# A change to a kernel

A Trainium2 kernel in raw Bass. Each change is traced through the code before it is run; then its result is given, and at the end why.

## The inputs

From the reference program:

~~~python
kernel_name = 'mk_metaformer_d2_conv_nhwc768_r4_4c4161'
~~~

The reference program's inputs, by name, type and shape:

~~~text
x: float32 [8, 16, 16, 192]
L0_conv_qkv_w: float32 [576, 192]
L0_conv_qkv_b: float32 [576]
L0_conv_proj_w: float32 [192, 192]
L0_conv_proj_b: float32 [192]
L0_conv_rel_pos_h: float32 [27, 16]
L0_conv_rel_pos_w: float32 [27, 16]
L0_ffn_in_weight: float32 [768, 192]
L0_ffn_in_bias: float32 [768]
L0_ffn_out_weight: float32 [768, 192]
L1_conv_w1: complex64 [4, 48, 48]
L1_conv_b1: complex64 [4, 48]
L1_conv_w2: complex64 [4, 48, 48]
L1_conv_b2: complex64 [4, 48]
L1_conv_Wb: float32 [192, 192]
L1_conv_bb: float32 [192]
L1_ffn_gate_w: float32 [8, 192]
L1_ffn_w1: float32 [8, 192, 768]
L1_ffn_b1: float32 [8, 768]
L1_ffn_w2: float32 [8, 768, 192]
L1_ffn_b2: float32 [8, 192]
~~~

## The kernel

This version passes the check below. Parts that the changes do not touch are left out, as marked.

~~~python
from contextlib import ExitStack
import concourse.bass as bass
from concourse import mybir
F32 = mybir.dt.float32
BF16 = mybir.dt.bfloat16
I32 = mybir.dt.int32
ALU = mybir.AluOpType
ACT = mybir.ActivationFunctionType
X = mybir.AxisListType.X
ds = bass.ds
P = 128
NIMG = 8
SIDE = 16
TOK = SIDE * SIDE
NTOK = NIMG * TOK
NT = NTOK // P
D = 192
C = 96
WS = 14
WIN = WS * WS
NH = 12
HD = 16
NPAIR = NH // 2
MAINC = WS * SIDE
EDGE = TOK - WIN
PAD0 = P
PAD1 = WIN - PAD0
KBLK = TOK + PAD1
KCOLS = PAD0 + NIMG * KBLK
HALF = 64
KROWS = HALF + 48
# ... lines 32 to 35 left out
HT = HID // P
FREQ = SIDE * (SIDE // 2 + 1)
FT = FREQ // 2
NE = 8
NTILE = 39
CAP = NTOK + P
FREE = NE * CAP
# ... lines 43 to 48 stand in the diff
MAX_AHEAD = 10
MAX_AT = [range(a, b) for a, b in ((10, 12), (12, 14), (14, 16), (16, 18), (18, 20), (20, 20),
                                   (0, 2), (2, 5), (5, 8), (8, 10))]
MAX_BANKS = (0, 1, 7)
SCORE_BANKS = (2, 3, 4)
LINKS = 31
# ... lines 55 to 60 stand in the diff
        def sb(name, shape, dt=F32, stack=ctx):
            return stack.enter_context(nc.sbuf_tensor(name, shape, dt))
        def sem(name):
            return ctx.enter_context(nc.semaphore(name))
        def dram(name, shape, dt=F32):
            return nc.dram_tensor(name, shape, dt, kind="Internal").ap()
        ps = ctx.enter_context(nc.psum_tensor("ps", [P, 8, 512], F32))
        q_d = [dram(f"q_d{k}", (D, NTOK), dt) for k, dt in enumerate((F32, BF16))]
        k_d = [dram(f"k_d{k}", (D, KCOLS), dt) for k, dt in enumerate((F32, BF16))]
        rel_d = [[dram(f"rel{r}_d{k}", (NH * WS, NTOK), dt) for r in "hw"] for k, dt in enumerate((F32, BF16))]
# ... lines 71 to 73 left out
        ident = sb("ident", [P, P])
        stat = sb("stat", [P, NT, 6])
        mv = sb("mv", [P, NT, 2])
        rstd = sb("rstd", [P, NT])
# ... lines 78 to 83 stand in the diff
        ka = sb("ka", [KROWS, 2, KCOLS], stack=att)
        kb = sb("kb", [KROWS, 2, KCOLS], BF16, stack=att)
        negm = sb("negm", [P, 2, 32], stack=att)
        nege = sb("nege", [P, 2, 8], stack=att)
# ... lines 88 to 109 stand in the diff
        ot = sb("ot", [P, 2, 512], stack=att)
        ott = sb("ott", [P, 512], stack=att)
        onr = sb("onr", [P, 512], stack=att)
# ... lines 113 to 186 left out
        carry4 = down("carry4", [1, 1])
# ... lines 188 to 197 stand in the diff
                 "a_x a_xf a_p1 a_y1 a_p2 a_y2 a_out moe_in xz "
                 "n_stat n_aggr n_var n_sd n_inv g_n g_t g_xt g_ps gchain g_exp g_both g_col g_rank g_run g_slot g_tab sc0 sc1 "
# ... lines 200 to 220 stand in the diff
                    copy(out_[:, :, 4 * WS * j:4 * WS * (j + 1)].rearrange("p b (r w) -> p r b w", r=4),
                         rows[:, :, 0:n].rearrange("p r (b w) -> p r b w", b=NIMG), "relh_ok")
                    copy(out_[:, :, MAINC + 8 * j:MAINC + 8 * (j + 1)].rearrange("p b (r w) -> p r b w", r=4),
                         rows[:, :, n:P].rearrange("p r (b w) -> p r b w", b=NIMG), "relh_ok")
                else:
                    cols = bank.rearrange("p (r b h) -> p r b h", r=4, b=NIMG)
                    full = out_[:, :, 0:MAINC].rearrange("p b (h w) -> p w b h", w=WS)
                    if j < 3:
                        copy(full[:, 4 * j:4 * j + 4], cols, "relw_ok")
# ... lines 230 to 237 stand in the diff
            return slice(e * HALF, e * HALF + AUG)
# ... lines 239 to 243 left out
        def _(sp):
            for name in from_one:
                sp.sem_inc(s[name], 1)
            def tokens(j):
                sp.dma_start(x[:, 4 * j:4 * j + 4, :], a["xp"].rearrange("t p d -> p t d")[:, 4 * j:4 * j + 4, :]
# ... lines 249 to 291 stand in the diff
                    r = e * HALF
                    sq = s[("lb" if low else "lf") + str(n)]
                    if queries_keys:
                        sp.dma_start(Q[r:r + HD, n, :], q_d[low][ds(HD * e + 2 * HD * p, HD), :]).then_inc(sq, 16)
                        sp.dma_start(K[r:r + HD, n, :], k_d[low][ds(HD * e + 2 * HD * p, HD), :]).then_inc(sq, 16)
                    if positions:
                        for kind in range(2):
                            sp.dma_start(Q[r + HD + WS * kind:r + HD + WS * (kind + 1), n, :],
                                         rel_d[low][kind][ds(WS * e + 2 * WS * p, WS), :]).then_inc(sq, 16)
            def max_rows(p, n):
                sp.wait_ge(s["m_row_ok"], 2 * p + 2)
                for e in range(2):
                    r = e * HALF + AUG - 1
                    row = qa[r:r + 1, n, :].rearrange("o (b t) -> o b t", b=NIMG)[:, :, 0:WIN]
                    sp.dma_start(row, mrow[8 * e:8 * e + 8, n, :]).then_inc(s["m_in"], 16)
                    row = qa[r:r + 1, n, :].rearrange("o (bp par t) -> o bp par t", bp=NIMG // 2, par=2)
# ... lines 308 to 338 stand in the diff
                    for e in range(2):
                        r = HALF * par + 32 * e
                        src = ot[r:r + HD, :, :].rearrange("p k t -> p (k t)").rearrange("p (bp t) -> p bp t", bp=4)
                        if to_dram:
                            dst = o_d[HD * e + 2 * HD * p:HD * e + 2 * HD * p + HD, :]
                        else:
                            first = HD * e + 2 * HD * p - C
# ... lines 346 to 424 left out
        def _(pool):
            done = [0]
            def alone(ins):
# ... lines 428 to 453 stand in the diff
            def late_op(ins):
                ins.then_inc(s["ones_ok"], 1)
# ... lines 456 to 462 stand in the diff
            late_op(nc.gpsimd.memset(xnp[:, :, :, BLK:], 1.0))
            nc.gpsimd.dma_start(wproj[0:C], a["wproj"][0:C]).then_inc(s["w2_in"], 16)
            nc.gpsimd.dma_start(wproj[C:C + 1], a["wproj"][C:C + 1]).then_inc(s["w2_in"], 16)
            for dst, name in ((wb, "wb"), (win, "win"), (wout, "wout"), (dft, "dft"), (idft, "idft"), (ab1, "ab1")):
                nc.gpsimd.dma_start(dst[:], a[name]).then_inc(s["w2_in"], 16)
            nc.gpsimd.dma_start(aw1[:], a["aw1"]).then_inc(s["w2_in"], 16)
            nc.gpsimd.dma_start(aw2[:], a["aw2"]).then_inc(s["w2_in"], 16)
            pool.wait_ge(s["w2_in"], 16 * 10)
# ... lines 471 to 518 left out
        def _(act):
            def copy(dst, src, done):
                nc.scalar.activation(dst, src, ACT.Copy).then_inc(s[done], 1)
# ... lines 522 to 525 left out
            act.wait_ge(s["spare_ok"], 1)
            prepare(ACT.Sqrt)
            parts = [0]
            def deviation(lo, hi):
# ... lines 530 to 559 stand in the diff
                        turn_max(p + 1, 1 - n)
                    act.wait_ge(s["t_ps"], 20 * p + tu + 1)
                    if tu < 4:
                        dst, src = pte[:, tu % 2, tu // 2, :], ps[:, SCORE_BANKS[tu % 3], 0:NIMG * EDGE]
                    else:
                        dst, src = pt[:, (tu - 4) % 8, :], ps[0:98, SCORE_BANKS[tu % 3], 0:2 * WIN]
                    nc.scalar.activation(dst, src, ACT.Exp).then_inc(s["t_exp"], 1)
            def turn_max(p, n):
                act.wait_ge(s["m_turned"], p + 1)
                nc.scalar.activation(mrow[:, n, :], ps[0:16, MAX_BANKS[2], 0:WIN], ACT.Copy).then_inc(s["m_row_ok"], 1)
# ... lines 570 to 577 stand in the diff
            exps(NPAIR - 2, 0, True)
            exps(NPAIR - 1, 1, False)
            def turned_tokens(group):
                act.wait_ge(s["t4"], 1 + group + 1)
                for c in range(2):
                    copy(xt[:, c, :], ps[:, c, :], "xt4_ok")
            def turned_hidden(group):
                act.wait_ge(s["t4"], 1 + group + 1)
# ... lines 586 to 676 left out
        def _(dve):
# ... lines 678 to 696 left out
            nc.vector.memset(spare[:], 1.0).then_inc(s["spare_ok"], 1)
# ... lines 698 to 704 left out
            def normal_image(u, t):
# ... lines 706 to 757 stand in the diff
                    e, b = mu % 2, mu // 2
                    dst = negm[0:98, n, 8 * e + b:8 * e + b + 17:16]
                    src = ps[0:98, MAX_BANKS[mu % 3], 0:2 * WIN].rearrange("p (q k) -> p q k", q=2)
                else:
                    e, hb = mu % 2, (mu - 16) // 2
                    dst = nege[:, n, 4 * e + 2 * hb:4 * e + 2 * hb + 2]
                    src = ps[:, MAX_BANKS[mu % 3], :].rearrange("p (q k) -> p q k", q=2)
                nc.vector.tensor_reduce(dst, src, X, ALU.max, negate=True).then_inc(s["m_red"], 1)
# ... lines 766 to 785 left out
            def pair(p, n):
# ... lines 787 to 793 left out
                for mu in range(MAX_AHEAD):
                    if p + 2 < NPAIR:
                        maxima(p + 2, n, mu)
# ... lines 797 to 807 stand in the diff
                pair(p, p % 2)
# ... lines 809 to 812 left out
            def onto_residual(t, bank, made, group_tile=None):
                xi = x[:, ds(t, 2), :]
                nc.vector.tensor_tensor(xi, xi, ps[:, bank, 0:2 * D].rearrange("p (k d) -> p k d", k=2), ALU.add
                                        ).then_inc(s["res"], 1)
# ... lines 817 to 1098 left out
        def _(pe):
            mm = nc.tensor.matmul
            def two(dst, lhs, rhs):
# ... lines 1102 to 1167 stand in the diff
                                      start=True, stop=True)
                        elif i < WS:
                            last = mm(dst, table, qi[:, :, i:MAINC:WS], start=True, stop=True)
# ... lines 1171 to 1178 stand in the diff
                    pe.wait_ge(s["m_row_ok"], 2 * p)
                if mu >= 3:
                    pe.wait_ge(s["m_red"], 20 * p + mu - 2)
# ... lines 1182 to 1261 left out
            def pair(p, n):
                first = p == 0
                for j in range(10):
# ... lines 1265 to 1270 left out
                    for mu in mus[:2]:
                        max_unit(whose, buf, mu)
# ... lines 1273 to 1279 stand in the diff
                    for mu in mus[2:]:
                        max_unit(whose, buf, mu)
# ... lines 1282 to 1299 stand in the diff
                pair(p, p % 2)
# ... lines 1301 to 1522 left out
def constants():
# ... lines 1524 to 1527 left out
    kconst = np.zeros((32, KCOLS), np.float32)
    def put(col, kh, kw, pens):
        kconst[kh, col] = 1
# ... lines 1531 to 1533 left out
        kconst[31, col] = 1
# ... lines 1535 to 1546 left out
    qconst = np.zeros((4, NIMG, TOK), np.float32)
    for i in range(3):
        qconst[i][:, win == i + 1] = BIG
    qconst = qconst.reshape(4, NTOK)
# ... lines 1551 to 1561 left out
    free_rows[:, D] = NTOK + np.arange(P)
# ... lines 1563 to 1568 stand in the diff
        "rev": np.broadcast_to(np.arange(NE, 0, -1, dtype=np.float32), (P, 4, NE)),
# ... lines 1570 to 1580 left out
def chunked(w, bias=None):
    import numpy as np
    n = w.shape[1]
    out = np.zeros((C + (bias is not None), 2, n), np.float32)
    out[:C] = w.reshape(2, C, n).transpose(1, 0, 2)
    if bias is not None:
        out[C, 1] = bias
    return out
def packed(w, b):
    import numpy as np
    cols = w.reshape(D, HT, P)
# ... lines 1592 to 1597 stand in the diff
    out = np.zeros((n * r, n * c), blocks.dtype)
    for i in range(n):
        out[i * r:(i + 1) * r, i * c:(i + 1) * c] = blocks[i]
    return out
def layout(v):
    import numpy as np
# ... lines 1604 to 1614 stand in the diff
    for n in range(4):
        first = HALF * (n % 2)
# ... lines 1617 to 1626 left out
        for part in range(2):
# ... lines 1628 to 1653 left out
~~~

## The check

Each version is built for the chip and then run in the instruction-level simulator with its race detector on. The run must end, and the outputs must be finite and agree with the reference within bounds. A version can fail by a data race, a semaphore race, a deadlock, NaN or inf, wrong values, a read of memory that it has not written, or a refusal by the build. The simulator fills memory that was never written with NaN and refuses most reads of bytes that still belong to an earlier tile.

## Change 1, to the kernel above

~~~diff
--- before.py
+++ after.py
@@ -43,6 +43,8 @@
 GROUPS = NT // 4
 DX = D + 4
 XB = 4
+FULL_Q, FULL_K, FULL_B, HALF_QK, HALF_B, WV = 0, P, 2 * P, 2 * P + C + C, 3 * P + C + C, 3 * P + 4 * C
+WQKV = WV + 3 * D
 W1W = HT * P + HT // 2 * P + HT
 BIG = -1.0e30
 DOWN, UP = 122144, 181376
@@ -55,6 +57,11 @@
 EARLY = 9
 INVERT_AT = 2
 TURN_AT = 6
+REL_BANKS = ((0, 1, 7, 4), (5, 6, 2, 3), (4, 2, 3, 5), (6, 4, 2, 3))
+VALUE_BANKS = ((2, 3), (5, 6))
+LAST_VALUE_BANK = 4
+VALUES_AT = {1: 3, 4: 4, 7: 5}
+LAST_REL_AT = {10: 2, 15: 3}
 PRODUCT_AT = {3: 0, 4: 1, 6: 2, 8: 3}
 def metaformer(nc, a, out):
     with ExitStack() as ctx:
@@ -78,6 +85,7 @@
         spare = sb("spare", [1, 16])
         att = ExitStack()
         v_all = sb("v_all", [P, 2 * NIMG + NIMG + 1, D], stack=att)
+        bv = sb("bv", [P, D], stack=att)
         vp = sb("vp", [P, 2, 2 * NIMG + NIMG + 1, 2, 32], stack=att)
         qa = sb("qa", [KROWS, 2, NTOK], stack=att)
         qb = sb("qb", [KROWS, 2, NTOK], BF16, stack=att)
@@ -88,22 +96,20 @@
         mrow = sb("mrow", [16, 2, WIN], stack=att)
         erow = sb("erow", [8, 2, P], stack=att)
         pre = ExitStack()
-        qt = sb("qt", [C, 2, NTOK], stack=pre)
-        relh = sb("relh", [C, WS, 84], stack=pre)
-        relw = sb("relw", [C, WS, 84], stack=pre)
-        lowq = sb("lowq", [C, 2, NTOK], BF16, stack=pre)
-        rels = sb("rels", [84, 2, NTOK], stack=pre)
-        proj = ExitStack()
-        xn1 = sb("xn1", [P, 2, 2, D], stack=proj)
-        xt1 = sb("xt1", [C + 1, 2, 2, KBLK], stack=proj)
-        pad_x = sb("pad_x", [C + 1, 2, PAD0], stack=proj)
-        wqkv = sb("wqkv", [C + 1, 2, 3 * D], stack=proj)
-        kst = sb("kst", [C, 2, 2, KBLK], stack=proj)
-        kpad = sb("kpad", [C, 2, PAD0], stack=proj)
-        lowk = sb("lowk", [C, 2, 2, KBLK], BF16, stack=proj)
-        lowp = sb("lowp", [C, 2, PAD0], BF16, stack=proj)
-        proj.close()
-        lowr = sb("lowr", [84, 2, NTOK], BF16, stack=pre)
+        qt = sb("qt", [P, 2, NTOK], stack=pre)
+        lowq = sb("lowq", [P, 2, NTOK], BF16, stack=pre)
+        kst = sb("kst", [P, 2, 2, KBLK], stack=pre)
+        kpad = sb("kpad", [P, 2, PAD0], stack=pre)
+        lowk = sb("lowk", [P, 2, 2, KBLK], BF16, stack=pre)
+        lowp = sb("lowp", [P, 2, PAD0], BF16, stack=pre)
+        xn1 = sb("xn1", [P, 2, 2, D], stack=pre)
+        bqk = sb("bqk", [P, 6], stack=pre)
+        rel8 = sb("rel8", [P, 2, WS, 8 * WS], stack=pre)
+        rel4 = sb("rel4", [P, 2, WS, 4 * WS], stack=pre)
+        rels = sb("rels", [8 * WS, 2, NTOK], stack=pre)
+        xt1 = sb("xt1", [P, NIMG, 2, KBLK], stack=pre)
+        wqkv = sb("wqkv", [P, WQKV], stack=pre)
+        lowr = sb("lowr", [8 * WS, 2, NTOK], BF16, stack=pre)
         pre.close()
         pt = sb("pt", [98, 8, 2 * WIN], stack=att)
         pte = sb("pte", [P, 2, 2, NIMG * EDGE], stack=att)
@@ -188,10 +194,10 @@
         xtm = down("xtm", [C, 2, 512])
         xst = down("xst", [P, 2, 2, P])
         rows = [over_xh("rows0", [P, 4, DX])] + [ht_end(f"rows{k}", [P, 4, DX]) for k in (1, 2)] + [rows3]
-        names = ("spare_ok x_in0 x_in1 x_in2 x_in3 ident_in rel_in w1_in w2_in w3_in "
+        names = ("spare_ok x_in0 x_in1 x_in2 x_in3 ident_in b_in bv_in rel_in w1_in wv_in w2_in w3_in "
                  "stat_ok aggr_ok var_ok sd_ok rstd_ok ones_ok zero_ok "
-                 "n1 t1 xt1_ok q1_ps k1_ps v1_ps q1_ok k1_ok v1_ok k1_out0 k1_out1 q1_out kp_out "
-                 "rel_ps relh_ok relw_ok rel_out0 rel_out1 low_ok k1_low q1_low c_low0 c_low1 "
+                 "n1 t1 xt1_ok q1_ps k1_ps b1_ps v1_ps q1_ok k1_ok v1_ok k1_out0 k1_out1 q1_out kp_out "
+                 "rel_ps relh_ok relw_ok rel_out0 rel_out1 low_ok0 low_ok1 low_ok2 low_ok3 k1_low q1_low bks_ok pad_ok "
                  "const_in lb0 lb1 lf0 lf1 v_pair "
                  "m_ps m_red m_turned m_row_ok m_in t_ps t_exp pv o_zero o_tr o_rec o_nrm o_ok o_out o_last0 o_last1 "
                  "ao_in p_ps res n4 t4 xt4_ok h_ps h_ok f_ps "
@@ -200,21 +206,24 @@
                  "tchain free_in res_out0 res_out1 "
                  "xs_in0 xs_in1 xs_in2 xs_in3 e_t e_xt e_wc e_h e_g e_y e_yb e_place e_wd e_w e_ys added0 added1")
         s = {n: sem(n) for n in names.split()}
-        from_one = ("xt1_ok q1_ok k1_ok k1_low v1_ok t1 k1_out0 k1_out1 o_ok t_exp pv o_out res t4 f_ps "
+        from_one = ("o_ok t_exp pv o_out res t4 f_ps "
                     "a_x a_y2 a_out e_ys").split()
         block = ctx.enter_context(nc.Block())
         def rel_done(eng, r):
-            eng.wait_ge(s[("relh_ok", "relw_ok")[r % 2]], (8, 5)[r % 2] * (r // 2 + 1))
+            eng.wait_ge(s[("relh_ok", "relw_ok")[r % 2]], (8, 5, 16, 11)[r])
         def keys_stored(eng):
             for k in range(2):
-                eng.wait_ge(s[f"k1_out{k}"], 1 + 16 * 4 * (NIMG // 2))
+                eng.wait_ge(s[f"k1_out{k}"], 64 * (NIMG // 2))
             eng.wait_ge(s["kp_out"], 64)
+        def last_heads(i, keys=False):
+            first = HALF * ((i >= NIMG // 2) != keys)
+            return slice(first, first + HALF)
         def rel_copies(eng, copy, r):
             kind = r % 2
             out_ = rels[:, kind, :].rearrange("p (b t) -> p b t", b=NIMG)
             for j in range(4):
                 eng.wait_ge(s["rel_ps"], 4 * r + j + 1)
-                bank = ps[0:84, 4 * kind + j, :]
+                bank = ps[0:8 * WS, REL_BANKS[r][j], :]
                 if kind == 0:
                     rows = bank.rearrange("p (r x) -> p r x", r=4)
                     n = NIMG * WS
@@ -230,8 +239,29 @@
                     else:
                         copy(full[:, 12:14], cols[:, 0:2], "relw_ok")
                         copy(out_[:, :, MAINC:].rearrange("p b (h w) -> p w b h", w=2), cols[:, 2:4], "relw_ok")
-        def low_rows(n):
-            return (qb[:, n, :], qa[:, n, :]), (kb[:, n, :], ka[:, n, :])
+        def last_rel_copies(eng, copy, r):
+            kind = r % 2
+            eng.wait_ge(s[f"rel_out{kind}"], 32)
+            for j in range(4):
+                jj, g = j // 2, j % 2
+                out_ = rels[0:4 * WS, kind, g * NTOK // 2:(g + 1) * NTOK // 2].rearrange("p (b t) -> p b t", b=4)
+                eng.wait_ge(s["rel_ps"], 4 * r + j + 1)
+                bank = ps[0:4 * WS, REL_BANKS[r][j], :]
+                if kind == 0:
+                    rows = bank.rearrange("p (r x) -> p r x", r=8)
+                    n = 4 * WS
+                    copy(out_[:, :, 8 * WS * jj:8 * WS * (jj + 1)].rearrange("p b (r w) -> p r b w", r=8),
+                         rows[:, :, 0:n].rearrange("p r (b w) -> p r b w", b=4), "relh_ok")
+                    copy(out_[:, :, MAINC + 16 * jj:MAINC + 16 * (jj + 1)].rearrange("p b (r w) -> p r b w", r=8),
+                         rows[:, :, n:HALF].rearrange("p r (b w) -> p r b w", b=4), "relh_ok")
+                else:
+                    cols = bank.rearrange("p (r b h) -> p r b h", r=8, b=4)
+                    full = out_[:, :, 0:MAINC].rearrange("p b (h w) -> p w b h", w=WS)
+                    if jj == 0:
+                        copy(full[:, 0:8], cols, "relw_ok")
+                    else:
+                        copy(full[:, 8:14], cols[:, 0:6], "relw_ok")
+                        copy(out_[:, :, MAINC:].rearrange("p b (h w) -> p w b h", w=2), cols[:, 6:8], "relw_ok")
         def key_cols(b):
             return PAD0 + b * KBLK
         def head(e):
@@ -249,43 +279,33 @@
                              ).then_inc(s[f"x_in{j}"], 16)
             tokens(0)
             sp.dma_start(ident[:], a["ident"]).then_inc(s["ident_in"], 16)
-            sp.dma_start(wqkv[0:C], a["wqkv"][0:C]).then_inc(s["w1_in"], 16)
-            sp.dma_start(wqkv[C:C + 1], a["wqkv"][C:C + 1]).then_inc(s["w1_in"], 16)
+            sp.dma_start(wqkv[:, 0:WV], a["wqkv"][:, 0:WV]).then_inc(s["w1_in"], 16)
+            sp.dma_start(bqk[:, 0:4], a["bqk"]).then_inc(s["b_in"], 16)
             for j in range(1, 4):
                 tokens(j)
-            sp.dma_start(relh[:], a["relh"]).then_inc(s["rel_in"], 16)
-            sp.dma_start(relw[:], a["relw"]).then_inc(s["rel_in"], 16)
-            sp.wait_ge(s["zero_ok"], 8)
-            for n in range(2):
-                for e in range(2):
-                    sp.dma_start(qa[e * HALF + 44:e * HALF + 48, n, :], a["qconst"]).then_inc(s["const_in"], 16)
-                    sp.dma_start(ka[e * HALF + 16:e * HALF + 48, n, :], a["kconst"]).then_inc(s["const_in"], 16)
+            sp.dma_start(wqkv[:, WV:], a["wqkv"][:, WV:]).then_inc(s["wv_in"], 16)
+            sp.dma_start(bv[:], a["bv"].broadcast_to([P, D])).then_inc(s["bv_in"], 16)
+            sp.dma_start(rel8[:], a["rel8"]).then_inc(s["rel_in"], 16)
+            sp.dma_start(rel4[:], a["rel4"]).then_inc(s["rel_in"], 16)
+            sp.wait_ge(s["pad_ok"], 8)
+            for low, pad in enumerate((kpad, lowp)):
+                sp.dma_start(k_d[low][0:P, 0:PAD0], pad[:, 0, :]).then_inc(s["kp_out"], 16)
+                sp.dma_start(k_d[low][P:D, 0:PAD0], pad[0:HALF, 1, :]).then_inc(s["kp_out"], 16)
+            for i in range(NIMG):
+                u = i % 2
+                cols = slice(PAD0 + i * KBLK, PAD0 + (i + 1) * KBLK)
+                sp.wait_ge(s["k1_low"], 2 * i + 2)
+                for low, src in enumerate((kst, lowk)):
+                    sp.dma_start(k_d[low][0:P, cols], src[:, u, 0, :]).then_inc(s[f"k1_out{u}"], 16)
+                    sp.dma_start(k_d[low][P:D, cols], src[last_heads(i, True), u, 1, :]).then_inc(s[f"k1_out{u}"], 16)
             sp.dma_start(xs_d[FREE:, :], a["free_rows"]).then_inc(s["free_in"], 16)
-            with sp.Fori(0, NIMG // 2) as it:
-                for u in range(2):
-                    sp.wait_ge(s["k1_low"], 1 + 2 * it + u + 1)
-                    for gq in range(2):
-                        sp.dma_start(k_d[0][gq * C:(gq + 1) * C, ds(PAD0 + KBLK * u + it * (2 * KBLK), KBLK)],
-                                     kst[:, u, gq, :]).then_inc(s[f"k1_out{u}"], 16)
-                        sp.dma_start(k_d[1][gq * C:(gq + 1) * C, ds(PAD0 + KBLK * u + it * (2 * KBLK), KBLK)],
-                                     lowk[:, u, gq, :]).then_inc(s[f"k1_out{u}"], 16)
-            sp.wait_ge(s["q1_ok"], 1 + NIMG)
-            for gq in range(2):
-                sp.dma_start(q_d[0][gq * C:(gq + 1) * C, :], qt[:, gq, :]).then_inc(s["q1_out"], 16)
-            sp.wait_ge(s["q1_low"], 1)
-            for gq in range(2):
-                sp.dma_start(q_d[1][gq * C:(gq + 1) * C, :], lowq[:, gq, :]).then_inc(s["q1_out"], 16)
-            sp.wait_ge(s["k1_ok"], 1 + NIMG + 1)
-            sp.wait_ge(s["k1_low"], 1 + NIMG + 1)
-            for gq in range(2):
-                sp.dma_start(k_d[0][gq * C:(gq + 1) * C, 0:PAD0], kpad[:, gq, :]).then_inc(s["kp_out"], 16)
-                sp.dma_start(k_d[1][gq * C:(gq + 1) * C, 0:PAD0], lowp[:, gq, :]).then_inc(s["kp_out"], 16)
             def store_rels(r):
-                gq, kind = r // 2, r % 2
+                kind, rows = r % 2, (slice(0, 8 * WS), slice(8 * WS, 12 * WS))[r // 2]
+                n = rows.stop - rows.start
                 rel_done(sp, r)
-                sp.dma_start(rel_d[0][kind][gq * 84:(gq + 1) * 84, :], rels[:, kind, :]).then_inc(s[f"rel_out{kind}"], 16)
-                sp.wait_ge(s["low_ok"], r + 1)
-                sp.dma_start(rel_d[1][kind][gq * 84:(gq + 1) * 84, :], lowr[:, kind, :]).then_inc(s[f"rel_out{kind}"], 16)
+                sp.dma_start(rel_d[0][kind][rows, :], rels[0:n, kind, :]).then_inc(s[f"rel_out{kind}"], 16)
+                sp.wait_ge(s[f"low_ok{r}"], 1)
+                sp.dma_start(rel_d[1][kind][rows, :], lowr[0:n, kind, :]).then_inc(s[f"rel_out{kind}"], 16)
             def load_pair(p, n, low, queries_keys=True, positions=True):
                 Q, K = (qb, kb) if low else (qa, ka)
                 for e in range(2):
@@ -308,31 +328,29 @@
                     sp.dma_start(row[:, :, :, WIN:],
                                  erow[4 * e:4 * e + 4, n, :].rearrange("p (par t) -> p par t", par=2)[:, :, 4:]
                                  ).then_inc(s["m_in"], 16)
-            store_rels(0)
             keys_stored(sp)
-            sp.wait_ge(s["q1_out"], 64)
-            sp.wait_ge(s["c_low0"], 2)
-            sp.wait_ge(s["c_low1"], 2)
+            sp.wait_ge(s["q1_out"], 16 * 2 * NIMG)
             load_pair(0, 0, 1, positions=False)
             load_pair(0, 0, 0, positions=False)
-            sp.wait_ge(s["low_ok"], 2)
-            for e in range(2):
-                for kind in range(2):
+            for kind in range(2):
+                sp.wait_ge(s[f"low_ok{kind}"], 1)
+                for e in range(2):
                     first = e * HALF + HD + WS * kind
                     sp.dma_start(qb[first:first + WS, 0, :], lowr[WS * e:WS * e + WS, kind, :]
                                  ).then_inc(s["lb0"], 16)
+            store_rels(0)
             store_rels(1)
             for k in range(2):
                 sp.wait_ge(s[f"rel_out{k}"], 32)
+            load_pair(1, 1, 1)
             load_pair(0, 0, 0, queries_keys=False)
-            load_pair(1, 1, 1)
+            max_rows(0, 0)
             store_rels(2)
-            max_rows(0, 0)
             store_rels(3)
             load_pair(1, 1, 0)
+            load_pair(2, 0, 1)
             for k in range(2):
                 sp.wait_ge(s[f"rel_out{k}"], 64)
-            load_pair(2, 0, 1)
             def store_outputs(p, to_dram):
                 sp.wait_ge(s["o_ok"], 1 + 2 * p + 2)
                 for par in range(2):
@@ -428,26 +446,39 @@
                 ins.then_inc(s["zero_ok"], 1)
                 done[0] += 1
                 pool.wait_ge(s["zero_ok"], done[0])
-            alone(nc.gpsimd.memset(xt1[:], 0.0))
-            alone(nc.gpsimd.memset(pad_x[:], 0.0))
-            alone(nc.gpsimd.memset(xt1[C:C + 1, :, :, :], 1.0))
-            alone(nc.gpsimd.memset(pad_x[C:C + 1, :, :], 1.0))
+            alone(nc.gpsimd.memset(xt1[:, :, :, TOK:], 0.0))
+            alone(nc.gpsimd.memset(v_all[:, 3 * NIMG, :], 0.0))
             alone(nc.gpsimd.memset(vp[:, :, :, :, HD:], 1.0))
             for n in range(2):
-                alone(nc.gpsimd.memset(ka[:, n, :], 0.0))
-            alone(nc.gpsimd.memset(qa[:], 0.0))
-            pool.wait_ge(s["const_in"], 16 * 8)
-            for k, (dst, src) in enumerate(low_rows(0)):
-                nc.gpsimd.tensor_copy(dst, src).then_inc(s["c_low0"], 1)
-                pool.wait_ge(s["c_low0"], k + 1)
+                for e in range(2):
+                    nc.gpsimd.dma_start(qa[e * HALF + 44:e * HALF + 48, n, :], a["qconst"]).then_inc(s["const_in"], 16)
+                    nc.gpsimd.dma_start(ka[e * HALF + 16:e * HALF + 48, n, :], a["kconst"]).then_inc(s["const_in"], 16)
+                    nc.gpsimd.dma_start(qb[e * HALF + 44:e * HALF + 48, n, :], a["qconst_low"].bitcast(BF16)
+                                        ).then_inc(s["const_in"], 16)
+                    nc.gpsimd.dma_start(kb[e * HALF + 16:e * HALF + 48, n, :], a["kconst_low"].bitcast(BF16)
+                                        ).then_inc(s["const_in"], 16)
+            for i in range(0, NIMG, 2):
+                cols = slice(i * TOK, (i + 2) * TOK)
+                pool.wait_ge(s["q1_low"], 2 * i + 4)
+                for low, src in enumerate((qt, lowq)):
+                    nc.gpsimd.dma_start(q_d[low][0:P, cols], src[:, 0, cols]).then_inc(s["q1_out"], 16)
+                    nc.gpsimd.dma_start(q_d[low][P:D, cols], src[last_heads(i), 1, cols]).then_inc(s["q1_out"], 16)
             def values(p, nbuf):
                 for lo, hi, rows in ((0, 2 * NIMG, 98), (2 * NIMG, 3 * NIMG + 1, P)):
-                    nc.gpsimd.tensor_copy(
+                    nc.gpsimd.tensor_tensor(
                         vp[0:rows, nbuf, lo:hi, :, 0:HD],
-                        v_all[0:rows, lo:hi, ds(p * 32, 32)].rearrange("p k (e d) -> p k e d", e=2)
+                        v_all[0:rows, lo:hi, ds(p * 32, 32)].rearrange("p k (e d) -> p k e d", e=2),
+                        bv[0:rows, ds(p * 32, 32)].rearrange("p (e d) -> p e d", e=2).unsqueeze(1).broadcast_to(
+                            [rows, hi - lo, 2, HD]), ALU.add
                     ).then_inc(s["v_pair"], 1)
                     pool.wait_ge(s["v_pair"], p * 2 + (1 if lo == 0 else 2))
-            pool.wait_ge(s["v1_ok"], 1 + 2 * NIMG + 1)
+            for r in (2, 3):
+                rel_done(pool, r)
+                pool.wait_ge(s["lb0"], 128)
+                pool.wait_ge(s[f"rel_out{r % 2}"], 32)
+                nc.gpsimd.tensor_copy(lowr[0:4 * WS, r % 2, :], rels[0:4 * WS, r % 2, :]).then_inc(s[f"low_ok{r}"], 1)
+            pool.wait_ge(s["bv_in"], 16)
+            pool.wait_ge(s["v1_ok"], 2 * NIMG)
             values(0, 0)
             values(1, 1)
             lates = [0]
@@ -456,7 +487,7 @@
                 lates[0] += 1
                 pool.wait_ge(s["ones_ok"], lates[0])
             keys_stored(pool)
-            pool.wait_ge(s["q1_out"], 64)
+            pool.wait_ge(s["q1_out"], 16 * 2 * NIMG)
             for k in range(2):
                 pool.wait_ge(s[f"rel_out{k}"], 64)
             late_op(nc.gpsimd.memset(ao[C:C + 1, :, :], 1.0))
@@ -530,30 +561,39 @@
                 parts[0] += 1
                 act.wait_ge(s["var_ok"], parts[0])
                 nc.scalar.activation(rstd[:, lo:hi], rstd[:, lo:hi], ACT.Sqrt).then_inc(s["sd_ok"], 1)
-            act.wait_ge(s["zero_ok"], 4)
             deviation(0, 4)
-            def turned_image(i, u):
-                act.wait_ge(s["t1"], 1 + i + 1)
-                copy(xt1[0:C, u, :, 0:TOK], ps[0:C, u, :].rearrange("p (c t) -> p c t", c=2), "xt1_ok")
-            def queries(i, u, first):
+            def turned_image(i):
+                act.wait_ge(s["t1"], i + 1)
+                copy(xt1[:, i, :, 0:TOK], ps[:, i % 2, :].rearrange("p (c t) -> p c t", c=2), "xt1_ok")
+            def queries(i):
+                cols = slice(i * TOK, (i + 1) * TOK)
+                rows = last_heads(i)
                 act.wait_ge(s["q1_ps"], i + 1)
-                copy(qt[:, :, ds(first, TOK)], ps[0:C, 2, :].rearrange("p (g t) -> p g t", g=2), "q1_ok")
-            turned_image(0, 0)
+                nc.scalar.activation(qt[:, 0, cols], ps[:, 2 + 3 * (i % 2), 0:TOK], ACT.Identity, bias=bqk[:, 0:1]
+                                     ).then_inc(s["q1_ok"], 1)
+                act.wait_ge(s["b1_ps"], i + 1)
+                nc.scalar.activation(qt[rows, 1, cols], ps[rows, 3 + 3 * (i % 2), 0:TOK], ACT.Identity,
+                                     bias=bqk[rows, 1:2]).then_inc(s["q1_ok"], 1)
+                act.wait_ge(s["q1_ok"], 2 * i + 2)
+                copy(lowq[:, 0, cols], qt[:, 0, cols], "q1_low")
+                copy(lowq[rows, 1, cols], qt[rows, 1, cols], "q1_low")
+            act.wait_ge(s["b_in"], 16)
+            turned_image(0)
             deviation(4, NT)
-            with act.Fori(0, NIMG // 2 - 1) as it:
-                for u in range(2):
-                    turned_image(2 * it + u + 1, 1 - u)
-                    queries(2 * it + u, u, u * TOK + it * (2 * TOK))
-            turned_image(NIMG - 1, 1)
-            act.wait_ge(s["const_in"], 16 * 8)
-            low = low_rows(1)
-            copy(*low[0], "c_low1")
-            queries(NIMG - 2, 0, (NIMG - 2) * TOK)
-            copy(*low[1], "c_low1")
-            queries(NIMG - 1, 1, (NIMG - 1) * TOK)
-            act.wait_ge(s["q1_ok"], 1 + NIMG)
-            nc.scalar.activation(lowq[:], qt[:], ACT.Copy).then_inc(s["q1_low"], 1)
+            for i in range(NIMG):
+                if i + 1 < NIMG:
+                    turned_image(i + 1)
+                queries(i)
+            def image_values(i):
+                a_, b_ = VALUE_BANKS[i % 2]
+                act.wait_ge(s["v1_ps"], i + 1)
+                copy(v_all[:, 2 * NIMG + i, :], ps[:, LAST_VALUE_BANK, 0:D], "v1_ok")
+                copy(v_all[0:98, 2 * i:2 * i + 2, :], ps[0:98, a_:b_ + 1, 0:D], "v1_ok")
+            image_values(0)
             rel_copies(act, copy, 1)
+            for i in range(1, 6):
+                image_values(i)
+            last_rel_copies(act, copy, 3)
             def exps(p, n, more):
                 for tu in range(20):
                     if tu == 2 * TURN_AT and more:
@@ -570,8 +610,8 @@
                 nc.scalar.activation(erow[:, n, :], ps[0:8, MAX_BANKS[2], 2 * P:3 * P], ACT.Copy).then_inc(s["m_row_ok"], 1)
             prepare(ACT.Exp)
             turn_max(0, 0)
-            act.wait_ge(s["rel_out1"], 32)
-            rel_copies(act, copy, 3)
+            for i in (6, 7):
+                image_values(i)
             with act.Fori(0, NPAIR // 2 - 1) as it:
                 for n in range(2):
                     exps(2 * it + n, n, True)
@@ -706,52 +746,46 @@
                 for k in range(2):
                     normal(xn1[:, u, k:k + 1, :], t + k).then_inc(s["n1"], 1)
             normal_image(0, 0)
+            dve.wait_ge(s["b_in"], 16)
+            nc.vector.tensor_scalar(bqk[:, 4:6], bqk[:, 2:4], HD ** -0.5, None, ALU.mult).then_inc(s["bks_ok"], 1)
             normal_image(1, 2)
+            dve.wait_ge(s["bks_ok"], 1)
+            for q in range(2):
+                bias = bqk[:, 4 + q:5 + q]
+                nc.vector.tensor_copy(kpad[:, q, :], bias.broadcast_to([P, PAD0])).then_inc(s["pad_ok"], 1)
+                nc.vector.tensor_copy(lowp[:, q, :], bias.broadcast_to([P, PAD0])).then_inc(s["pad_ok"], 1)
+                for dst in (kst, lowk):
+                    nc.vector.tensor_copy(dst[:, :, q, TOK:], bias.unsqueeze(2).broadcast_to([P, 2, PAD1])
+                                          ).then_inc(s["pad_ok"], 1)
+            dve.wait_ge(s["pad_ok"], 8)
             for j in range(1, 4):
                 first_stats(j)
             variances(1, 4, NT, 1e-6)
             inv_std(4, NT)
-            def keys_values(i, u, outs, t2):
+            def keys(i, u):
+                rows = last_heads(i, True)
                 dve.wait_ge(s["k1_ps"], i + 1)
-                dve.wait_ge(s[f"k1_out{u}"], 1 + outs)
-                nc.vector.tensor_scalar(kst[:, u, :, :], ps[0:C, 3:5, 0:KBLK], HD ** -0.5, None, ALU.mult
-                                        ).then_inc(s["k1_ok"], 1)
-                dve.wait_ge(s["k1_ok"], 1 + i + 1)
-                nc.vector.tensor_copy(lowk[:, u], kst[:, u]).then_inc(s["k1_low"], 1)
-                dve.wait_ge(s["v1_ps"], t2 + 1)
-                nc.vector.tensor_copy(v_all[0:98, ds(t2, 2), :],
-                                      ps[0:98, 5, 0:2 * D].rearrange("p (k d) -> p k d", k=2)).then_inc(s["v1_ok"], 1)
-                dve.wait_ge(s["v1_ps"], t2 + 2)
-                nc.vector.tensor_copy(v_all[:, ds(i + 2 * NIMG, 1), :], ps[:, 6:7, 0:D]).then_inc(s["v1_ok"], 1)
-            with dve.Fori(0, NIMG // 2 - 1) as it:
-                for u in range(2):
-                    dve.wait_ge(s["t1"], 1 + 2 * it + u + 1)
-                    normal_image(u, it * 4 + 2 * u + 4)
-                    keys_values(2 * it + u, u, it * 64, it * 4 + 2 * u)
-            for i in (NIMG - 2, NIMG - 1):
-                keys_values(i, i % 2, 64 * (NIMG // 2 - 1), 2 * i)
-            dve.wait_ge(s["k1_ps"], NIMG + 1)
-            nc.vector.tensor_scalar(kpad[:], ps[0:C, 3, 0:2 * PAD0].rearrange("p (g t) -> p g t", g=2), HD ** -0.5, None,
-                                    ALU.mult).then_inc(s["k1_ok"], 1)
-            dve.wait_ge(s["k1_ok"], 1 + NIMG + 1)
-            nc.vector.tensor_copy(lowp[:], kpad[:]).then_inc(s["k1_low"], 1)
-            dve.wait_ge(s["v1_ps"], 2 * NIMG + 1)
-            nc.vector.tensor_copy(v_all[:, 3 * NIMG, :], ps[:, 5, 0:D]).then_inc(s["v1_ok"], 1)
+                if i >= 2:
+                    dve.wait_ge(s[f"k1_out{u}"], 64 * (i // 2))
+                nc.vector.tensor_scalar(kst[:, u, 0, 0:TOK], ps[:, 4 + 3 * u, 0:TOK], bqk[:, 2:3], HD ** -0.5,
+                                        ALU.add, ALU.mult).then_inc(s["k1_ok"], 1)
+                dve.wait_ge(s["b1_ps"], i + 1)
+                nc.vector.tensor_scalar(kst[rows, u, 1, 0:TOK], ps[rows, 3 + 3 * u, 0:TOK], bqk[rows, 3:4], HD ** -0.5,
+                                        ALU.add, ALU.mult).then_inc(s["k1_ok"], 1)
+                dve.wait_ge(s["k1_ok"], 2 * i + 2)
+                nc.vector.tensor_copy(lowk[:, u, 0, 0:TOK], kst[:, u, 0, 0:TOK]).then_inc(s["k1_low"], 1)
+                nc.vector.tensor_copy(lowk[rows, u, 1, 0:TOK], kst[rows, u, 1, 0:TOK]).then_inc(s["k1_low"], 1)
+            for i in range(NIMG):
+                if i + 2 < NIMG:
+                    dve.wait_ge(s["t1"], i + 1)
+                    normal_image(i % 2, 2 * i + 4)
+                keys(i, i % 2)
             def copy(dst, src, done):
                 nc.vector.tensor_copy(dst, src).then_inc(s[done], 1)
-            def relative(r):
-                if r % 2 == 0:
-                    if r >= 2:
-                        dve.wait_ge(s["rel_out0"], 32)
-                    rel_copies(dve, copy, r)
+            rel_copies(dve, copy, 0)
+            for r in range(2):
                 rel_done(dve, r)
-                if r >= 2:
-                    dve.wait_ge(s[f"rel_out{r % 2}"], 32)
-                if r >= 2:
-                    dve.wait_ge(s["lb0"], 128)
-                copy(lowr[:, r % 2, :], rels[:, r % 2, :], "low_ok")
-            for r in range(3):
-                relative(r)
+                copy(lowr[:, r, :], rels[:, r, :], f"low_ok{r}")
             def maxima(p, n, mu):
                 dve.wait_ge(s["m_ps"], 20 * p + mu + 1)
                 if mu < 16:
@@ -797,11 +831,12 @@
                     step = mu - MAX_AHEAD + 4
                     if step >= 0:
                         sums_out(p, 0, step)
-            nc.vector.memset(onr[:], 0.0).then_inc(s["o_zero"], 1)
             for mu in range(20):
                 maxima(0, 0, mu)
+                if LAST_REL_AT.get(mu) == 2:
+                    last_rel_copies(dve, copy, 2)
+            nc.vector.memset(onr[:], 0.0).then_inc(s["o_zero"], 1)
             dve.wait_ge(s["o_zero"], 1)
-            relative(3)
             for mu in range(MAX_AHEAD):
                 maxima(1, 1, mu)
             for p in range(NPAIR):
@@ -1102,66 +1137,70 @@
                 mm(dst, lhs(0)[0:C], rhs(0)[0:C], start=True, stop=False)
                 return mm(dst, lhs(1), rhs(1), start=False, stop=True)
             pe.wait_ge(s["ident_in"], 16)
-            pe.wait_ge(s["zero_ok"], 4)
-            def turn_image(i, u, first=False):
+            def turn_image(i):
                 pe.wait_ge(s["n1"], 2 * i + 2)
-                if not first:
-                    pe.wait_ge(s["xt1_ok"], i)
+                if i >= 2:
+                    pe.wait_ge(s["xt1_ok"], i - 1)
                 for k in range(2):
                     for c in range(2):
-                        last = nc.tensor.transpose(ps[0:C, u, c * TOK + k * P:c * TOK + (k + 1) * P],
-                                                   xn1[:, u, k, c * C:(c + 1) * C], ident[:])
+                        last = nc.tensor.transpose(ps[:, i % 2, c * TOK + k * P:c * TOK + (k + 1) * P],
+                                                   xn1[:, i % 2, k, HALF * c:HALF * c + P], ident[:])
                 last.then_inc(s["t1"], 1)
-            def project_image(i, u):
-                pe.wait_ge(s["xt1_ok"], 1 + i + 1)
-                pe.wait_ge(s["q1_ok"], 1 + i)
-                for gq in range(2):
-                    last = two(ps[0:C, 2, gq * TOK:(gq + 1) * TOK], lambda c: wqkv[:, c, gq * C:(gq + 1) * C],
-                               lambda c: xt1[:, u, c, 0:TOK])
-                last.then_inc(s["q1_ps"], 1)
-                pe.wait_ge(s["k1_ok"], 1 + i)
-                for gq in range(2):
-                    last = two(ps[0:C, 3 + gq, 0:KBLK], lambda c: wqkv[:, c, D + gq * C:D + (gq + 1) * C],
-                               lambda c: xt1[:, u, c, :])
-                last.then_inc(s["k1_ps"], 1)
-                pe.wait_ge(s["v1_ok"], 1 + 2 * i)
-                for k in range(2):
-                    last = two(ps[0:98, 5, k * D:(k + 1) * D], lambda c: xt1[:, u, c, 98 * k:98 * k + 98],
-                               lambda c: wqkv[:, c, 2 * D:])
+            def halves(q):
+                return slice(HALF * q, HALF * q + HALF)
+            def project_image(i):
+                pe.wait_ge(s["xt1_ok"], i + 1)
+                if i >= 2:
+                    pe.wait_ge(s["q1_ok"], 2 * (i - 1))
+                    pe.wait_ge(s["k1_ok"], 2 * (i - 1))
+                bank = 2 + 3 * (i % 2)
+                part = HALF * (i >= NIMG // 2)
+                xt_ = xt1[:, i, :, 0:TOK]
+                queries, both, keys = (ps[:, bank + m, 0:TOK] for m in range(3))
+                mm(queries, wqkv[:, FULL_Q:FULL_Q + P], xt_[:, 1], start=True, stop=False)
+                mm(keys, wqkv[:, FULL_K:FULL_K + P], xt_[:, 0], start=True, stop=False)
+                mm(both, wqkv[:, FULL_B + part:FULL_B + part + P], xt_[:, 1], start=True, stop=False)
+                mm(queries, wqkv[halves(0), HALF_QK:HALF_QK + P], xt_[halves(0), 0], start=False, stop=True
+                   ).then_inc(s["q1_ps"], 1)
+                mm(keys, wqkv[halves(1), HALF_QK:HALF_QK + P], xt_[halves(1), 1], start=False, stop=True
+                   ).then_inc(s["k1_ps"], 1)
+                mm(both, wqkv[halves(0), HALF_B + part:HALF_B + part + P], xt_[halves(0), 0], start=False, stop=True
+                   ).then_inc(s["b1_ps"], 1)
+            def image_values(i):
+                if i >= 2:
+                    pe.wait_ge(s["v1_ok"], 2 * (i - 1))
+                banks = VALUE_BANKS[i % 2]
+                out_ = [ps[0:98, banks[q], 0:D] for q in range(2)] + [ps[:, LAST_VALUE_BANK, 0:D]]
+                cols = [slice(98 * q, 98 * q + 98) for q in range(2)] + [slice(WIN, KBLK)]
+                for m, q in enumerate((0, 1, 0)):
+                    if m == 2:
+                        pe.wait_ge(s["v1_ok"], 2 * i)
+                    mm(out_[m], xt1[:, i, 1 - q, cols[m]], wqkv[:, WV + q * D:WV + (q + 1) * D], start=True, stop=False)
+                for m, q in enumerate((0, 1, 0)):
+                    last = mm(out_[m], xt1[halves(q), i, q, cols[m]], wqkv[halves(q), WV + 2 * D:WV + 3 * D],
+                              start=False, stop=True)
                 last.then_inc(s["v1_ps"], 1)
-                two(ps[:, 6, 0:D], lambda c: xt1[:, u, c, WIN:KBLK], lambda c: wqkv[:, c, 2 * D:]
-                    ).then_inc(s["v1_ps"], 1)
-            turn_image(0, 0, first=True)
-            pe.wait_ge(s["w1_in"], 32)
-            with pe.Fori(0, NIMG // 2 - 1) as it:
-                for u in range(2):
-                    turn_image(2 * it + u + 1, 1 - u)
-                    project_image(2 * it + u, u)
-            turn_image(NIMG - 1, 1)
-            for i in (NIMG - 2, NIMG - 1):
-                project_image(i, i % 2)
-            pe.wait_ge(s["k1_ok"], 1 + NIMG)
-            for gq in range(2):
-                last = two(ps[0:C, 3, gq * PAD0:(gq + 1) * PAD0], lambda c: wqkv[:, c, D + gq * C:D + (gq + 1) * C],
-                           lambda c: pad_x[:, c, :])
-            last.then_inc(s["k1_ps"], 1)
-            pe.wait_ge(s["v1_ok"], 1 + 2 * NIMG)
-            two(ps[:, 5, 0:D], lambda c: pad_x[:, c, :], lambda c: wqkv[:, c, 2 * D:]).then_inc(s["v1_ps"], 1)
-            pe.wait_ge(s["rel_in"], 32)
-            pe.wait_ge(s["q1_ok"], 1 + NIMG)
-            pe.wait_ge(s["k1_ok"], 1 + NIMG + 1)
-            pe.wait_ge(s["v1_ok"], 1 + 2 * NIMG + 1)
+            turn_image(0)
+            pe.wait_ge(s["w1_in"], 16)
+            for i in range(NIMG):
+                if i + 1 < NIMG:
+                    turn_image(i + 1)
+                project_image(i)
+            pe.wait_ge(s["zero_ok"], 1)
+            pe.wait_ge(s["wv_in"], 16)
+            pe.wait_ge(s["q1_ok"], 2 * (NIMG - 1))
+            pe.wait_ge(s["k1_ok"], 2 * (NIMG - 1))
+            image_values(0)
             def relative(r):
-                gq, kind = r // 2, r % 2
-                qi = qt[:, gq, :].rearrange("p (b t) -> p b t", b=NIMG)
+                kind = r % 2
+                qi = qt[:, 0, :].rearrange("p (b t) -> p b t", b=NIMG)
                 for j in range(4):
-                    bank = 4 * kind + j
-                    if r >= 2:
-                        rel_done(pe, r - 2)
+                    if (r, j) == (0, 3):
+                        pe.wait_ge(s["v1_ok"], 2)
                     for q in range(4):
                         i = 4 * j + q
-                        table = (relw if kind else relh)[:, i % WS, :]
-                        dst = ps[0:84, bank, q * P:(q + 1) * P]
+                        table = rel8[:, kind, i % WS, :]
+                        dst = ps[0:8 * WS, REL_BANKS[r][j], q * P:(q + 1) * P]
                         if kind == 0:
                             mm(dst[:, 0:NIMG * WS], table, qi[:, :, WS * i:WS * i + WS], start=True, stop=True)
                             last = mm(dst[:, NIMG * WS:P], table, qi[:, :, MAINC + 2 * i:MAINC + 2 * i + 2],
@@ -1171,8 +1210,34 @@
                         else:
                             last = mm(dst, table, qi[:, :, MAINC + i - WS:TOK:2], start=True, stop=True)
                     last.then_inc(s["rel_ps"], 1)
-            for r in range(3):
+            def last_relative(r):
+                kind = r % 2
+                for jj in range(2):
+                    for q in range(8):
+                        i = 8 * jj + q
+                        for g in range(2):
+                            table = rel4[halves(g), kind, i % WS, :]
+                            qi = qt[halves(g), 1, g * NTOK // 2:(g + 1) * NTOK // 2].rearrange("p (b t) -> p b t", b=4)
+                            dst = ps[0:4 * WS, REL_BANKS[r][2 * jj + g], q * HALF:(q + 1) * HALF]
+                            if kind == 0:
+                                mm(dst[:, 0:4 * WS], table, qi[:, :, WS * i:WS * i + WS], start=True, stop=True)
+                                last = mm(dst[:, 4 * WS:HALF], table, qi[:, :, MAINC + 2 * i:MAINC + 2 * i + 2],
+                                          start=True, stop=True)
+                            elif i < WS:
+                                last = mm(dst, table, qi[:, :, i:MAINC:WS], start=True, stop=True)
+                            else:
+                                last = mm(dst, table, qi[:, :, MAINC + i - WS:TOK:2], start=True, stop=True)
+                            if q == 7:
+                                last.then_inc(s["rel_ps"], 1)
+            pe.wait_ge(s["rel_in"], 32)
+            pe.wait_ge(s["q1_ok"], 2 * NIMG)
+            pe.wait_ge(s["k1_ok"], 2 * NIMG)
+            for r in range(2):
                 relative(r)
+            for r in range(2):
+                rel_done(pe, r)
+            image_values(1)
+            image_values(2)
             def max_unit(p, n, mu):
                 bank = MAX_BANKS[mu % 3]
                 if mu == 2:
@@ -1273,7 +1338,6 @@
                     if j == 0:
                         if not first:
                             product(p - 1, 1 - n, 4)
-                        pe.wait_ge(s["v_pair"], 2 * p + 2)
                         pe.wait_ge(s[f"lf{n}"], 128 * (p // 2 + 1))
                         pe.wait_ge(s["m_in"], 64 * p + 64)
                     score_units(p, n, j)
@@ -1282,18 +1346,27 @@
                     if j in PRODUCT_AT:
                         if PRODUCT_AT[j] == 0:
                             pe.wait_ge(s["o_tr"], 2 * p)
+                            pe.wait_ge(s["v_pair"], 2 * p + 2)
                         product(p, n, PRODUCT_AT[j])
-            pe.wait_ge(s["const_in"], 16 * 8)
+            rel_done(pe, 0)
+            pe.wait_ge(s["const_in"], 16 * 16)
             pe.wait_ge(s["lb0"], 128)
-            for r in (1, 2):
-                rel_done(pe, r)
             for mu in range(20):
                 max_unit(0, 0, mu)
+                if mu in VALUES_AT:
+                    image_values(VALUES_AT[mu])
+                if mu in LAST_REL_AT:
+                    r = LAST_REL_AT[mu]
+                    if r == 2:
+                        pe.wait_ge(s["v1_ok"], 12)
+                    else:
+                        rel_done(pe, 2)
+                    last_relative(r)
             max_turn(0, 0)
-            pe.wait_ge(s["m_row_ok"], 2)
-            relative(3)
+            rel_done(pe, 3)
+            for i in (6, 7):
+                image_values(i)
             pe.wait_ge(s["lb1"], 128)
-            rel_done(pe, 3)
             for mu in range(MAX_AHEAD):
                 max_unit(1, 1, mu)
             for p in range(NPAIR):
@@ -1563,6 +1636,7 @@
     return {
         "ident": np.eye(P, dtype=np.float32),
         "kconst": kconst, "qconst": qconst,
+        "kconst_low": low_words(kconst), "qconst_low": low_words(qconst),
         "dft": dft.reshape(2, P, 2 * FREQ).transpose(1, 0, 2),
         "idft": idft.reshape(2, FT, 2, TOK).transpose(1, 0, 2, 3),
         "tri": np.triu(np.ones((P, P), np.float32), 1),
@@ -1592,6 +1666,10 @@
     full = [cols[64:, m] if m % 2 == 0 else cols[:P, m] for m in range(HT)]
     half = [np.concatenate([cols[:64, m], cols[P:, m + 1]]) for m in range(0, HT, 2)]
     return np.concatenate(full + half + [b.reshape(HT, P).T], 1)
+def low_words(z):
+    import numpy as np
+    bits = (np.ascontiguousarray(z, np.float32).view(np.uint32) >> 16).astype(np.uint16)
+    return bits.view(np.int32)
 def diagonal(blocks):
     import numpy as np
     n, r, c = blocks.shape
@@ -1604,11 +1682,20 @@
     order = window_order()
     arr = dict(constants())
     arr["xp"] = v["x"].reshape(NIMG, TOK, D)[:, order].reshape(NT, P, D)
-    arr["wqkv"] = chunked(v["L0_conv_qkv_w"].T, v["L0_conv_qkv_b"])
+    wt, qkv_b = v["L0_conv_qkv_w"].T, v["L0_conv_qkv_b"]
+    wq, wk, wv = wt[:, 0:D], wt[:, D:2 * D], wt[:, 2 * D:]
+    both = np.concatenate([wq[:, P:], wk[:, P:], wq[:, P:]], 1)
+    arr["wqkv"] = np.concatenate(
+        [wq[64:, :P], wk[:P, :P], both[64:], np.concatenate([wq[:64, :P], wk[P:, :P]]),
+         np.concatenate([both[:64], np.zeros((64, D), np.float32)]),
+         wv[64:], wv[:P], np.concatenate([wv[:64], wv[P:]])], 1)
+    arr["bqk"] = np.stack([part for b in (qkv_b[0:D], qkv_b[D:2 * D]) for part in (b[:P], np.tile(b[P:], 2))], 1)
+    arr["bv"] = qkv_b[2 * D:].reshape(1, D)
     arr["wproj"] = chunked(v["L0_conv_proj_w"].T, v["L0_conv_proj_b"])
-    for name, key in (("relh", "L0_conv_rel_pos_h"), ("relw", "L0_conv_rel_pos_w")):
-        tab = v[key]
-        arr[name] = np.stack([diagonal(np.stack([tab[i + WS - 1 - np.arange(WS)].T] * 6)) for i in range(WS)], 1)
+    tabs = [[tab[i + WS - 1 - np.arange(WS)].T for i in range(WS)]
+            for tab in (v["L0_conv_rel_pos_h"], v["L0_conv_rel_pos_w"])]
+    arr["rel8"] = np.stack([np.stack([diagonal(np.stack([t] * 8)) for t in ts], 1) for ts in tabs], 1)
+    arr["rel4"] = np.stack([np.stack([np.tile(diagonal(np.stack([t] * 4)), (2, 1)) for t in ts], 1) for ts in tabs], 1)
     arr["win"] = packed(v["L0_ffn_in_weight"].T, v["L0_ffn_in_bias"])
     arr["wout"] = v["L0_ffn_out_weight"].reshape(HT, P, D).transpose(1, 0, 2)
     arr["wb"] = np.zeros((P, 2, D), np.float32)
~~~

### Trace

1. The diff in order.
 - Constants: weight offsets, `REL_BANKS`, `VALUE_BANKS`, `LAST_VALUE_BANK = 4`, and the schedules `VALUES_AT` and `LAST_REL_AT`.
 - SBUF: adds `bv`, widens `qt`/`lowq`/`kst`, gives `xt1` eight images, and adds `bqk`, `rel8`, `rel4`. `lowr` no longer reuses projection space.
 - Semaphores: adds `b_in bv_in wv_in b1_ps low_ok0..3 bks_ok pad_ok`. Seven projection semaphores and both `k1_out` lose their seed of 1.
 - SP: new loads, key stores, relative-position stores and their order.
 - Pool: smaller memsets, constant DMAs, q stores, `lowr` copies 2 and 3, bias added in `values`.
 - ACT: q with bias, values, relative copies 1 and 3.
 - DVE: k with bias, pads, relative copies 0 and 2, `onr` memset later.
 - PE: new projection, values and relative parts; the `v_pair` wait moves from `j == 0` to the first product.
 - Host: new weight packing and bf16 words.

2. Is the weight algebra complete? `xt1` chunk 0 holds channels 0..127 and chunk 1 holds 64..191. Queries use `wq[64:]` on chunk 1 plus `wq[:64]` on rows 0..63 of chunk 0. Keys use `wk[:P]` on chunk 0 plus `wk[P:]` on rows 64..127 of chunk 1. Offsets are 0, 128, 256, 448, 576, 768, with width 1344, matching the concatenation. For images 0..3 `both` gives q in rows 0..63 and k in 64..127; `part = 64` swaps them. `last_heads` returns 0 for q and 64 for k at i=0, and the reverse at i=7. The algebra closes.

3. Do ACT and DVE collide on the `both` bank? ACT reads one 64-row half and DVE the other. The Trainium skill's PSUM page makes bank × 32-partition quadrant the collision unit, so disjoint halves are allowed. PE reuses banks at i=2 after `q1_ok >= 2` and `k1_ok >= 2`, and at i=7 after 12 of each. Closed.

4. Key and query stores. `pad_ok` counts 2 × 4 = 8. Image 2 rewrites `kst` slot 0 after `k1_out0 >= 64`, image 6 after 192; each image adds 4 × 16 = 64, and the final total is 256. `q1_out` gets 16 DMAs, 256 = 16·2·8. The pool waits `q1_low >= 4` for i=0 and 16 for i=6, so both halves exist. `const_in` gets 16 DMAs. Rows 0..15, 16..43 and 44..47 of each query half have writers. Rows 48..63 lie outside each 48-row head span, given `KROWS = HALF + 48`.

5. Relative counts. r=0 makes 8 `relh_ok`, r=2 another 8, total 16. r=1 makes 5, and r=3 makes 1+1+2+2 = 6, total 11. These match `(8, 5, 16, 11)`. In `last_relative` the two row halves write different banks, such as 4 and 2, so within one call the row tiles never share a bank.

6. Can the interleaving deadlock? At mu=10 PE needs `v1_ok >= 12`; ACT supplies images 0..5 after copy 1. DVE then waits for `rel_out0 >= 32`, stored by SP before `max_rows`. ACT's r=3 copy waits for `rel_out1 >= 32`, also earlier on SP. PE at mu=15 waits for DVE's r=2. `max_rows` waits for `turn_max`, which follows all of these. No cycle appears.

7. Space. Pre-attention tiles: 16384+8192+5184+1024+2592+512+3072+32+12544+6272+16384+20736+5376+8192 = 106496, with `bqk` rounded to 32. Attention tiles before them: 19200+768+12800+16384+8192+21760+10880+256+64+1568+1024 = 92896. With `x` at 12288 (its declaration is left out) and 1152 for the small tiles the sum is 212832. The SBUF page's roughly 208 KiB is 212992. It only just fits, with the left-out lines 71 to 73 the only doubt.

8. Overlays. `pt` covers old `qt`; its readers are ACT's `lowq` copies, ordered through `q1_low`, the q DMAs, ordered through `q1_out` and `lb0`, and PE's relative matmuls, before `t_ps` in PE order. `onr` falls over `kst`; its DMA readers are finished before SP issues `lb0` loads, which PE awaits before `m_ps`. Closed.

9. Bank use by values. Image 0 takes 2, 3, 4 after image 6's projection is drained. Relative (0,3) takes bank 4 after `v1_ok >= 2`. Images 1 and 2 follow `rel_done` of 0 and 1. Images 3..5 use 5/6 or 2/3, each after the copy two images back, and bank 4 after `v1_ok >= 2*i`. Image 6 follows `rel_done(pe, 3)`. Image 7 writes banks 5, 6, and bank 4 after `v1_ok >= 14`.

10. What does PE await before scores reuse bank 4 after image 7? The removed line `pe.wait_ge(s["v_pair"], 2 * p + 2)` stood at `j == 0`. The pool raises `v_pair` only after `v1_ok >= 16`, so it covered ACT's last value copies. It now sits under `PRODUCT_AT[j] == 0`, which is j=3.

11. Waits between image 7 and j=3, for p=0. `image_values(7)` proves `v1_ok >= 14`, which frees banks 2 and 3, hence units 0 and 1. `lb1` and `lf0` come from SP loads issued before `max_rows`. `m_in >= 64` rests on `turn_max(0, 0)`, which ACT issues before `for i in (6, 7): image_values(i)`. The `max_unit` waits use `m_red`, from DVE, and `m_row_ok >= 2`, again before the copies. None of these proves `v1_ok >= 15`.

12. Does unit 2 have another wait? ACT reads unit tu from `SCORE_BANKS[tu % 3]`, so unit 2 is bank 4, issued about j=1. A three-bank rotation needs exps up to tu-3 only; for p=0, tu=2 that is none, and `t_exp` is seeded with 1. Unit 3 would need exp 0, which follows the value copies on ACT, but unit 2 precedes it. The body of `score_units` is left out, so an extra wait there cannot be excluded. On the printed lines, ACT's `ps[:, LAST_VALUE_BANK, 0:D]` read of image 7 and PE's unit 2 write are unordered. Fourteen gated maxima usually separate them in time, but time is no ordering.

13. Weighing. Algebra, counts, overlays and the deadlock paths close; the space sum is tight but fits. The fault to be met first is the unordered reuse of PSUM bank 4 at the first pair's third score unit, which a detector following semaphores would report. Its uncertainty is the unseen score code. The forecast is a data race.

Verdict before the run: it fails with a data race (chance of passing: 42 in 100).

### Result

The version passed the check.

## Why change 1 passed

A near version failed with a semaphore race:

~~~text
SemaphoreRace: Activation (I-1613) waits for semaphore $106 b_in >= 16, which can be met by SP (I-162) (incremented it to 16) and also by SP (I-167) (incremented it to 32): on hardware the wait may pass after either.
~~~

From that version to this one (the hunks that bear on the fault; 6 others are left out):

~~~diff
--- before.py
+++ after.py
@@ -194,5 +195,5 @@
         xst = down("xst", [P, 2, 2, P])
         rows = [over_xh("rows0", [P, 4, DX])] + [ht_end(f"rows{k}", [P, 4, DX]) for k in (1, 2)] + [rows3]
-        names = ("spare_ok x_in0 x_in1 x_in2 x_in3 ident_in b_in rel_in w1_in wv_in w2_in w3_in "
+        names = ("spare_ok x_in0 x_in1 x_in2 x_in3 ident_in b_in bv_in rel_in w1_in wv_in w2_in w3_in "
                  "stat_ok aggr_ok var_ok sd_ok rstd_ok ones_ok zero_ok "
                  "n1 t1 xt1_ok q1_ps k1_ps b1_ps v1_ps q1_ok k1_ok v1_ok k1_out0 k1_out1 q1_out kp_out "
@@ -284,5 +285,5 @@
                 tokens(j)
             sp.dma_start(wqkv[:, WV:], a["wqkv"][:, WV:]).then_inc(s["wv_in"], 16)
-            sp.dma_start(bv[:], a["bv"].broadcast_to([P, D])).then_inc(s["b_in"], 16)
+            sp.dma_start(bv[:], a["bv"].broadcast_to([P, D])).then_inc(s["bv_in"], 16)
             sp.dma_start(rel8[:], a["rel8"]).then_inc(s["rel_in"], 16)
             sp.dma_start(rel4[:], a["rel4"]).then_inc(s["rel_in"], 16)
@@ -477,5 +478,5 @@
                 pool.wait_ge(s[f"rel_out{r % 2}"], 32)
                 nc.gpsimd.tensor_copy(lowr[0:4 * WS, r % 2, :], rels[0:4 * WS, r % 2, :]).then_inc(s[f"low_ok{r}"], 1)
-            pool.wait_ge(s["b_in"], 32)
+            pool.wait_ge(s["bv_in"], 16)
             pool.wait_ge(s["v1_ok"], 2 * NIMG)
             values(0, 0)
~~~

The change puts two bias loads in flight. ACT and DVE need only the first: `act.wait_ge(s["b_in"], 16)` guards reads of `bqk`. This version keeps it sound with `sp.dma_start(bv[:], ...).then_inc(s["bv_in"], 16)` and `pool.wait_ge(s["bv_in"], 16)`, so only the `bqk` load can bring `b_in` to 16.

In the near version both loads raised `b_in` and Pool waited for 32. The message names that pair: ACT's wait for 16 "can be met by SP (I-162)" and by SP (I-167). The rule is the message's, and the DMA page supports it. Completion is not FIFO per issuing engine, and with two DMAs on one semaphore the later one's engine increments can help fill the count. ACT could then read `bqk` before it has landed.

In this version the third value product has its own bank, with `if m == 2: pe.wait_ge(s["v1_ok"], 2 * i)`, and a `k1_ok` wait stands before `image_values(0)`, which covers DVE's read of image 6's keys in bank 4. The message does not tie these lines to any failure.

The trace in hindsight. Steps 10 and 11 hold on the printed lines; step 12 went wrong, and the forecast of step 13 with it. From `t_exp` being seeded step 12 assumed a three-bank rotation wait inside `score_units`, and that unit 2 issues about j=1. It turned that into an unordered write of bank 4. The printed lines support only an open question: `image_values(7)` itself proves `v1_ok >= 14`, and no printed wait proves 15. The checker accepted the order. Which instruction supplies it is not shown, and the pass settles nothing about the chip.

Step 1 miscounted the lost seeds: besides both `k1_out`, six semaphores leave `from_one` (`xt1_ok`, `q1_ok`, `k1_ok`, `k1_low`, `v1_ok`, `t1`), not seven. Step 6 put all of images 0..5 after copy 1, but ACT runs `image_values(0)` before `rel_copies(act, copy, 1)`, and PE's wait for `v1_ok >= 2` in `relative(0)` needs that order.

No step visited the bias semaphores, though step 1 listed them. `then_inc(s["b_in"], 16)` for `bqk`, `then_inc(s["bv_in"], 16)` for `bv`, and the matching waits show one producer for each awaited value, which closes the risk the near version met.

Recounts of `pad_ok` 8, `q1_out` 256, the relative-copy counts and the 212832-byte sum agree with the code.

To carry over. When a change adds small DMA loads whose consumers wait at different points, check for each intermediate wait that no other DMA raises the same semaphore, unless its increment is ordered after that wait or after the increments that the wait counts. An ordering gap inferred from an assumed wait is a question, not a fault found.
